# A change to a kernel

A Trainium2 kernel in Tile. Each change is traced through the code before it is run; then its result is given, and at the end why.

## The inputs

From the reference program:

~~~python
kernel_name = 'mk_adaln_ffn_d1_seqx_r4_8bed85'
~~~

The reference program's inputs, by name, type and shape:

~~~text
x: float32 [64, 64, 1024]
cond_128: float32 [64, 128]
fside_S_0: float32 [64]
L0_cond_weight: float32 [64, 16, 9]
L0_cond_c_weight: float32 [64, 128]
L0_ffn_gate: float32 [8, 16]
L0_ffn_kernel: float32 [1024, 1024]
L0_ffn_bias: float32 [1024]
L0_ffn_lora_A: float32 [16, 32, 1024]
L0_ffn_lora_B: float32 [16, 1024, 32]
L0_ffn_lora_A_shared: float32 [32, 1024]
L0_ffn_lora_B_shared: float32 [1024, 32]
~~~

## The kernel

This version passes the check below.

~~~python
from contextlib import ExitStack
import concourse.bass as bass
import concourse.tile as tile
from concourse import mybir
from concourse.masks import make_identity
from concourse._compat import with_exitstack
F32 = mybir.dt.float32
F32R = mybir.dt.float32r
ALU = mybir.AluOpType
PSUM = bass.MemoryType.PSUM
P = 128
NS, C, L = 64, 64, 1024
G, CG, OG, KW = 4, 16, 16, 9
D = 1024
NB, NL, R = 8, 16, 32
NT = NS // 2
BT = NT // NB
JB = 129
CH = ((0, 352), (352, 320), (672, 352))
CA = 1
DS = 3 * R
NBIAS = 2
AW = 8 * R
@with_exitstack
def adaln_ffn(ctx: ExitStack, tc: tile.TileContext, xt, x, tw, w0, w1, w2, la, lb, gt,
              las, lbs, cw, ct, fs, bias, out):
    nc = tc.nc
    wsrc = (w0, w1, w2)
    const = ctx.enter_context(tc.tile_pool(name="const", bufs=1))
    pcv = ctx.enter_context(tc.tile_pool(name="pcv", bufs=2, space=PSUM))
    pmm = ctx.enter_context(tc.tile_pool(name="pmm", bufs=5, space=PSUM))
    pax = ctx.enter_context(tc.tile_pool(name="pax", bufs=1, space=PSUM))
    raw = ctx.enter_context(tc.tile_pool(name="raw", bufs=4))
    dram = ctx.enter_context(tc.tile_pool(name="dram", bufs=2, space=bass.MemoryType.DRAM))
    work = ctx.enter_context(tc.tile_pool(name="work", bufs=2))
    def f32(t):
        return t.bitcast(F32)
    def hi_of(dst, src):
        nc.scalar.copy(dst, src)
    def lo_of(dst, src, hi, eng=None):
        (eng or nc.vector).tensor_tensor(dst, src, f32(hi), ALU.subtract)
    xin, xsp = {}, {}
    def load(i, parts=1):
        t = work.tile([P, G, 2, JB], F32, tag="xt", name=f"xt{i}", bufs=2)
        xin[i] = t
        n = G // parts
        return [lambda g=g: nc.sync.dma_start(t[:, g:g + n], xt[i][:, g:g + n]) for g in range(0, G, n)]
    def split(i, parts=1):
        t = xin.pop(i)
        h = work.tile([P, G, 2, JB], F32R, tag="xh", name=f"xh{i}", bufs=2)
        l = work.tile([P, G, 2, JB], F32R, tag="xl", name=f"xl{i}", bufs=2)
        n = G // parts
        xsp[i] = (h, l)
        def part(g):
            s = slice(g, g + n)
            hi_of(h[:, s], t[:, s])
            lo_of(l[:, s], t[:, s], h[:, s])
        return [lambda g=g: part(g) for g in range(0, G, n)]
    twr = work.tile([P, 2, G, P], F32, tag="v", name="twr", bufs=1)
    cwt = const.tile([P, G, P], F32, name="cwt")
    ctt = const.tile([P, NS], F32, name="ctt")
    fst = const.tile([P, G], F32, name="fst")
    gat = const.tile([P, NL, NB], F32, name="gat")
    x0 = load(0, 2)
    nc.sync.dma_start(twr[:, :, 0:2], tw[:, :, 0:2])
    x0[0]()
    nc.scalar.dma_start(ctt, ct)
    nc.scalar.dma_start(cwt, cw)
    nc.scalar.dma_start(fst, fs)
    nc.sync.dma_start(twr[:, :, 2:4], tw[:, :, 2:4])
    x0[1]()
    sar = work.tile([DS, D], F32, tag="xr", name="sar", bufs=2)
    sbr = work.tile([DS, D], F32, tag="xr", name="sbr", bufs=2)
    nc.scalar.dma_start(sar, las)
    nc.scalar.dma_start(sbr, lbs)
    nc.scalar.dma_start(gat, gt)
    th = const.tile([P, 2, G, P], F32R, name="th")
    tl = const.tile([P, 2, G, P], F32R, name="tl")
    s0 = split(0, 2)
    for n, g in enumerate((0, 2)):
        s = (slice(None), slice(None), slice(g, g + 2))
        hi_of(th[s], twr[s])
        lo_of(tl[s], twr[s], th[s])
        s0[n]()
    cadd = const.tile([P, G, NS], F32, name="cadd")
    pc = pmm.tile([P, G, NS], F32, tag="mm", name="pc")
    def context():
        for g in range(G):
            nc.tensor.matmul(pc[:, g, :], cwt[:, g, :], ctt, start=True, stop=True)
        nc.vector.tensor_tensor(cadd, pc, fst.unsqueeze(2).to_broadcast([P, G, NS]), ALU.add)
    ysp = {}
    def conv(i, parts=1):
        h, l = xsp.pop(i)
        v = work.tile([P, G, 2, P], F32, tag="v", name=f"v{i}", bufs=1)
        z = work.tile([P, 8, P], F32, tag="z", name=f"z{i}", bufs=1)
        for hf in range(2):
            ps = pcv.tile([P, 2, 2, P], F32, tag="cv", name=f"cv{i}_{hf}")
            for gg in range(2):
                g = 2 * hf + gg
                prods = [(kt, a, b) for kt in range(2) for a, b in ((th, h), (tl, h), (th, l))]
                for n, (kt, a, b) in enumerate(prods):
                    nc.tensor.matmul(ps[:, gg], a[:, kt, g, :], b[:, g, :, kt:kt + P],
                                     start=(n == 0), stop=(n == len(prods) - 1))
            if i == 0 and hf == 0:
                context()
            g0 = 2 * hf
            c = cadd[:, g0:g0 + 2, 2 * i:2 * i + 2]
            nc.vector.tensor_tensor(v[:, g0:g0 + 2], ps, c.unsqueeze(3).to_broadcast([P, 2, 2, P]), ALU.add)
            nc.vector.transpose(
                z[:, :, hf * 64:hf * 64 + 64].rearrange("p k (m o) -> p m k o", o=OG),
                v[:, g0:g0 + 2].rearrange("p g n j -> p (g n j)"))
        yh = work.tile([P, 8, P], F32R, tag="yh", name=f"yh{i}", bufs=2)
        yl = work.tile([P, 8, P], F32R, tag="yl", name=f"yl{i}", bufs=2)
        n = P // parts
        for m in range(0, P, n):
            s = (slice(None), slice(None), slice(m, m + n))
            hi_of(yh[s], z[s])
            lo_of(yl[s], z[s], yh[s])
        ysp[i] = (yh, yl)
    sa = work.tile([DS, 8, P], F32R, tag="ot", name="sa", bufs=2)
    sb = work.tile([DS, D], F32R, tag="ot", name="sb", bufs=2)
    def shared():
        for dst, src, q in ((sa.rearrange("r k p -> r (k p)"), sar, 2), (sb, sbr, 1)):
            hi_of(dst, src)
            rows = slice(q * R, q * R + R)
            lo_of(dst[rows, :], src[rows, :], dst[rows, :], nc.vector)
    wh = [const.tile([P, 8, 352], F32R, name=f"wh{c}") for c in range(3)]
    wl = [const.tile([P, 8, 352], F32R, name=f"wl{c}") for c in range(3)]
    wst = {}
    def wload(c):
        for k0 in range(0, 8, 2):
            wr = raw.tile([P, 2, CH[c][1]], F32, tag="st", name=f"wr{c}_{k0}")
            nc.sync.dma_start(wr, wsrc[c][:, k0:k0 + 2, :])
            wst[c, k0] = wr
    def fold(c, pool=()):
        c0, n = CH[c]
        for k0 in range(0, 8, 2):
            wr = wst.pop((c, k0))
            for k in (k0, k0 + 1):
                ps = pcv.tile([P, n], F32, tag="cv", name=f"pf{c}_{k}")
                nc.tensor.matmul(ps, sa[:, k, :], sb[:, c0:c0 + n], start=True, stop=True)
                nc.vector.tensor_tensor(wr[:, k - k0, :], wr[:, k - k0, :], ps, ALU.add)
            h, l = wh[c][:, k0:k0 + 2, :n], wl[c][:, k0:k0 + 2, :n]
            hi_of(h, wr)
            lo_of(l, wr, h, nc.gpsimd if k0 in pool else None)
    lora = const.tile([P, NL, 2, AW], F32, name="lora")
    def lload(w, n0, n):
        src = (la, lb)[w]
        nc.sync.dma_start(lora[:, n0:n0 + n, w, :], src[:, n0:n0 + n, :])
    bst = [const.tile([DS + NBIAS, D], F32R, name=f"bst{n}") for n in range(2)]
    eff = {}
    def mix(b, part, n, eng):
        s = (slice(None), part)
        if n == 0:
            if b not in eff:
                eff[b] = work.tile([P, 2, AW], F32, tag="eff", name=f"eff{b}", bufs=2)
            eng.tensor_scalar(eff[b][s], lora[:, 0][s], gat[:, 0, b:b + 1], None, ALU.mult)
        else:
            eng.scalar_tensor_tensor(eff[b][s], lora[:, n][s], gat[:, n, b:b + 1], eff[b][s],
                                     ALU.mult, ALU.add)
    def put_a(b):
        e = eff[b][:, 0].rearrange("p (k r) -> p k r", r=R)
        h = wh[CA][:, :, 320:352]
        hi_of(h, e)
        lo_of(wl[CA][:, :, 320:352], e, h)
    def put_b(b):
        t = work.tile([P, 2, AW], F32R, tag="bhl", name=f"bhl{b}", bufs=1)
        hi_of(t[:, 0], eff[b][:, 1])
        lo_of(t[:, 1], eff[b][:, 1], t[:, 0])
        sc = dram.tile([P, 2, AW], F32, tag="bsc", name=f"bsc{b}")
        nc.sync.dma_start(sc, f32(t))
        for q, part in enumerate((0, 1, 0)):
            nc.sync.dma_start(
                f32(bst[b % 2][q * R:q * R + R, :]).rearrange("r (c d) -> r c d", d=AW),
                sc[:, part].rearrange("(c r) d -> r c d", r=R))
    axt = [const.tile([DS + NBIAS, P], F32R, name=f"axt{n}") for n in range(2)]
    ident = const.tile([P, P], F32, name="ident")
    acc, axs, xrs, ots = {}, {}, {}, {}
    def residual(i):
        xrs[i] = work.tile([P, D], F32, tag="xr", name=f"xr{i}", bufs=2)
        nc.sync.dma_start(xrs[i], x[i * P:(i + 1) * P, :])
    def turn(i):
        pt = pax.tile([DS, P], F32, tag="ax", name=f"pt{i}")
        nc.tensor.transpose(pt, axs.pop(i).rearrange("p a r -> p (a r)"), ident)
        at = axt[i % 2]
        hi_of(at[0:DS, :], pt)
        lo_of(at[2 * R:3 * R, :], pt[2 * R:3 * R, :], at[2 * R:3 * R, :])
    def product(i, c, between=None):
        yh, yl = ysp[i]
        n = CH[c][1]
        m = n + R if c == CA else n
        ps = pmm.tile([P, 352], F32, tag="mm", name=f"mm{i}_{c}")
        acc[i, c] = ps
        for k in range(8):
            for q, (a, b) in enumerate(((yh, wh), (yh, wl), (yl, wh))):
                nc.tensor.matmul(ps[:, :m], a[:, k, :], b[c][:, k, :m],
                                 start=(k == 0 and q == 0), stop=(k == 7 and q == 2))
            if k == 3 and between:
                between()
        if c == CA:
            t = work.tile([P, 3, R], F32, tag="axs", name=f"axs{i}")
            nc.scalar.copy(t, ps[:, 320:352].unsqueeze(1).to_broadcast([P, 3, R]))
            axs[i] = t
    def finish(i, c):
        c0, n = CH[c]
        if i not in ots:
            ots[i] = work.tile([P, D], F32, tag="ot", name=f"ot{i}", bufs=2)
        ot, ps = ots[i], acc.pop((i, c))
        nc.tensor.matmul(ps[:, :n], axt[i % 2], bst[(i // BT) % 2][:, c0:c0 + n],
                         start=False, stop=True, skip_group_check=True)
        nc.vector.tensor_tensor(ot[:, c0:c0 + n], ps[:, :n], xrs[i][:, c0:c0 + n], ALU.add)
    def store(i, c0=0, n=D):
        nc.sync.dma_start(out[i * P:(i + 1) * P, c0:c0 + n], ots[i][:, c0:c0 + n])
    shared()
    wload(0)
    for f in load(1):
        f()
    lload(0, 0, 8)
    wload(2)
    lload(0, 8, 8)
    wload(1)
    lload(1, 0, 8)
    lload(1, 8, 8)
    bia = const.tile([P, 8], F32, name="bia")
    bih = const.tile([P, NBIAS, 8], F32R, name="bih")
    nc.scalar.dma_start(bia, bias)
    conv(0, 2)
    fold(0, pool=(2, 6))
    split(1)[0]()
    conv(1)
    product(0, 0)
    fold(2, pool=(0, 4))
    make_identity(nc, ident)
    for n in range(NL):
        mix(0, 0, n, nc.vector)
    product(1, 0)
    product(0, 2)
    hi_of(bih[:, 0, :], bia)
    lo_of(bih[:, 1, :], bia, bih[:, 0, :])
    for t in bst:
        for n in range(NBIAS):
            nc.sync.dma_start(f32(t[DS + n:DS + n + 1, :]).rearrange("o (p d) -> o p d", p=P), f32(bih[:, n, :]))
    for t in axt:
        nc.vector.memset(f32(t[DS:DS + NBIAS, :]), 1.0)
    residual(0)
    residual(1)
    fold(1)
    put_a(0)
    for n in range(NL):
        mix(0, 1, n, nc.vector)
    put_b(0)
    product(1, 2)
    product(0, 1)
    for f in load(2):
        f()
    split(2)[0]()
    conv(2)
    turn(0)
    product(1, 1)
    for c in range(3):
        finish(0, c)
    store(0)
    turn(1)
    both = slice(0, 2)
    for i in range(2, NT):
        if i + 1 < NT:
            for f in load(i + 1):
                f()
            split(i + 1)[0]()
            conv(i + 1)
        if i == 2:
            for c in range(3):
                finish(1, c)
            store(1)
        b = i // BT
        if i % BT == 0:
            put_a(b)
        if i % BT == 2 and b + 1 < NB:
            for n in range(NL):
                mix(b + 1, both, n, nc.vector)
            put_b(b + 1)
        residual(i)
        product(i, 1)
        product(i, 0, lambda: turn(i))
        finish(i, 1)
        finish(i, 0)
        product(i, 2)
        finish(i, 2)
        store(i)
def kernel(x, cond_128, fside_S_0, L0_cond_weight, L0_cond_c_weight, L0_ffn_gate, L0_ffn_kernel,
           L0_ffn_bias, L0_ffn_lora_A, L0_ffn_lora_B, L0_ffn_lora_A_shared, L0_ffn_lora_B_shared):
    import numpy as np
    import concourse.bacc as bacc
    from concourse.bass_utils import run_bass_kernel_spmd
    f = np.float32
    x, cond, fside, w, c_w, gate, kern, bias, lo_a, lo_b, sh_a, sh_b = (
        np.asarray(a) for a in (
            x, cond_128, fside_S_0, L0_cond_weight, L0_cond_c_weight, L0_ffn_gate, L0_ffn_kernel,
            L0_ffn_bias, L0_ffn_lora_A, L0_ffn_lora_B, L0_ffn_lora_A_shared, L0_ffn_lora_B_shared))
    xp = np.zeros((NS, C, 8 * JB), f)
    xp[:, :, 4:4 + L] = x
    xt = xp.reshape(NT, 2, G, CG, JB, 8).transpose(0, 5, 3, 2, 1, 4).reshape(NT, P, G, 2, JB)
    tw = np.zeros((8, CG, 2, G, 8, OG), f)
    wg = w.reshape(G, OG, CG, KW)
    for kt in range(2):
        for ti in range(8):
            for to in range(8):
                k = 8 * kt + ti - to
                if 0 <= k < KW:
                    tw[ti, :, kt, :, to, :] = wg[:, :, :, k].transpose(2, 0, 1)
    tw = tw.reshape(P, 2, G, P)
    wk = kern.reshape(4, 32, 4, 2, D).transpose(2, 1, 0, 3, 4).reshape(P, 8, D)
    ws = [wk[:, :, c0:c0 + n] for c0, n in CH]
    la = lo_a.reshape(NL, R, 4, 32, 4, 2).transpose(4, 3, 0, 2, 5, 1).reshape(P, NL, AW)
    lb = lo_b.reshape(NL, 4, AW, R).transpose(1, 3, 0, 2).reshape(P, NL, AW)
    gt = np.broadcast_to(gate.T.reshape(1, NL, NB), (P, NL, NB))
    las = sh_a.reshape(R, 4, 32, 4, 2).transpose(0, 1, 4, 3, 2).reshape(R, D)
    las = np.concatenate([las] * 3)
    lbs = np.concatenate([sh_b.T] * 3)
    cw = np.broadcast_to(c_w.T.reshape(P, G, 1, OG), (P, G, 8, OG)).reshape(P, G, P)
    fs = np.broadcast_to(fside.reshape(G, 1, OG), (G, 8, OG)).reshape(G, P).T
    xr = x.reshape(NT, 2, G, OG, L).transpose(0, 2, 1, 3, 4).reshape(NS * C, L)
    given = [xt, xr, tw, *ws, la, lb, gt, las, lbs, cw, cond.T, fs, bias.reshape(P, 8)]
    nc = bacc.Bacc("TRN2", target_bir_lowering=False, num_devices=1)
    arrays, args = {}, []
    for n, a in enumerate(given):
        a = np.ascontiguousarray(a)
        arrays[f"in_{n}_dram"] = a
        args.append(nc.dram_tensor(f"in_{n}_dram", a.shape, mybir.dt.from_np(a.dtype), kind="ExternalInput").ap())
    args.append(nc.dram_tensor("out_0_dram", (NS * C, D), F32, kind="ExternalOutput").ap())
    with tile.TileContext(nc) as tc:
        adaln_ffn(tc, *args)
    r = run_bass_kernel_spmd(nc, [arrays], core_ids=[0])
    return np.ascontiguousarray(
        r.results[0]["out_0_dram"].reshape(NT, G, 2, OG, L).transpose(0, 2, 1, 3, 4)).reshape(NS, C, L)
~~~

## The check

Each version is built for the chip and then run in the instruction-level simulator with its race detector on. The run must end, and the outputs must be finite and agree with the reference within bounds. A version can fail by a data race, a semaphore race, a deadlock, NaN or inf, wrong values, a read of memory that it has not written, or a refusal by the build. The simulator fills memory that was never written with NaN and refuses most reads of bytes that still belong to an earlier tile. Tile gives a tile its slot at its first write; tiles of one tag take their slots in the order in which the code first writes them, while other ready work may be reordered; a deadlock over slots is found when the kernel is built. The race detector takes semaphore waits and drains, with what follows from them, as order. Queue order serves between TensorE's matmuls and transposes, except in the row-tile case below; on another engine it does not order a compute instruction's write after an earlier compute instruction's read, whatever the distance. It also counts as data races, when nothing orders them, two engines on one PSUM bank and 32-partition quadrant, reads included; two matmuls from different row tiles of one tiling mode into one bank and quadrant; and two Pool instructions in which different Q7 cores both read or both write the same 16 partitions, the cores being counted from each operand's start partition. A wait on an engine's compute instruction covers its earlier compute instructions. Most reads of SBUF or PSUM bytes last written under another tensor's name are refused, padding included.

## Change 1, to the kernel above

~~~diff
--- before.py
+++ after.py
@@ -20,6 +20,8 @@
 CA = 1
 DS = 3 * R
 NBIAS = 2
+E = mybir.EngineType
+ORDERED = (E.PE, E.DVE, E.Activation, E.Pool, E.SP)
 AW = 8 * R
 @with_exitstack
 def adaln_ffn(ctx: ExitStack, tc: tile.TileContext, xt, x, tw, w0, w1, w2, la, lb, gt,
@@ -40,90 +42,58 @@
     def lo_of(dst, src, hi, eng=None):
         (eng or nc.vector).tensor_tensor(dst, src, f32(hi), ALU.subtract)
     xin, xsp = {}, {}
-    def load(i, parts=1):
-        t = work.tile([P, G, 2, JB], F32, tag="xt", name=f"xt{i}", bufs=2)
-        xin[i] = t
-        n = G // parts
-        return [lambda g=g: nc.sync.dma_start(t[:, g:g + n], xt[i][:, g:g + n]) for g in range(0, G, n)]
-    def split(i, parts=1):
-        t = xin.pop(i)
-        h = work.tile([P, G, 2, JB], F32R, tag="xh", name=f"xh{i}", bufs=2)
-        l = work.tile([P, G, 2, JB], F32R, tag="xl", name=f"xl{i}", bufs=2)
-        n = G // parts
-        xsp[i] = (h, l)
-        def part(g):
-            s = slice(g, g + n)
-            hi_of(h[:, s], t[:, s])
-            lo_of(l[:, s], t[:, s], h[:, s])
-        return [lambda g=g: part(g) for g in range(0, G, n)]
-    twr = work.tile([P, 2, G, P], F32, tag="v", name="twr", bufs=1)
-    cwt = const.tile([P, G, P], F32, name="cwt")
-    ctt = const.tile([P, NS], F32, name="ctt")
-    fst = const.tile([P, G], F32, name="fst")
-    gat = const.tile([P, NL, NB], F32, name="gat")
-    x0 = load(0, 2)
-    nc.sync.dma_start(twr[:, :, 0:2], tw[:, :, 0:2])
-    x0[0]()
-    nc.scalar.dma_start(ctt, ct)
-    nc.scalar.dma_start(cwt, cw)
-    nc.scalar.dma_start(fst, fs)
-    nc.sync.dma_start(twr[:, :, 2:4], tw[:, :, 2:4])
-    x0[1]()
-    sar = work.tile([DS, D], F32, tag="xr", name="sar", bufs=2)
-    sbr = work.tile([DS, D], F32, tag="xr", name="sbr", bufs=2)
-    nc.scalar.dma_start(sar, las)
-    nc.scalar.dma_start(sbr, lbs)
-    nc.scalar.dma_start(gat, gt)
+    def load(i, g=0, n=G):
+        if i not in xin:
+            xin[i] = work.tile([P, G, 2, JB], F32, tag="xt", name=f"xt{i}", bufs=2)
+        nc.sync.dma_start(xin[i][:, g:g + n], xt[i][:, g:g + n])
+    def split(i, g=0, n=G, eng=None):
+        if i not in xsp:
+            xsp[i] = [work.tile([P, G, 2, JB], F32R, tag=t, name=f"{t}{i}", bufs=2) for t in ("xh", "xl")]
+        t, (h, l) = xin[i], xsp[i]
+        s = slice(g, g + n)
+        hi_of(h[:, s], t[:, s])
+        lo_of(l[:, s], t[:, s], h[:, s], eng)
     th = const.tile([P, 2, G, P], F32R, name="th")
     tl = const.tile([P, 2, G, P], F32R, name="tl")
-    s0 = split(0, 2)
-    for n, g in enumerate((0, 2)):
-        s = (slice(None), slice(None), slice(g, g + 2))
-        hi_of(th[s], twr[s])
-        lo_of(tl[s], twr[s], th[s])
-        s0[n]()
     cadd = const.tile([P, G, NS], F32, name="cadd")
-    pc = pmm.tile([P, G, NS], F32, tag="mm", name="pc")
-    def context():
-        for g in range(G):
-            nc.tensor.matmul(pc[:, g, :], cwt[:, g, :], ctt, start=True, stop=True)
-        nc.vector.tensor_tensor(cadd, pc, fst.unsqueeze(2).to_broadcast([P, G, NS]), ALU.add)
-    ysp = {}
-    def conv(i, parts=1):
-        h, l = xsp.pop(i)
-        v = work.tile([P, G, 2, P], F32, tag="v", name=f"v{i}", bufs=1)
-        z = work.tile([P, 8, P], F32, tag="z", name=f"z{i}", bufs=1)
-        for hf in range(2):
-            ps = pcv.tile([P, 2, 2, P], F32, tag="cv", name=f"cv{i}_{hf}")
-            for gg in range(2):
-                g = 2 * hf + gg
-                prods = [(kt, a, b) for kt in range(2) for a, b in ((th, h), (tl, h), (th, l))]
-                for n, (kt, a, b) in enumerate(prods):
-                    nc.tensor.matmul(ps[:, gg], a[:, kt, g, :], b[:, g, :, kt:kt + P],
-                                     start=(n == 0), stop=(n == len(prods) - 1))
-            if i == 0 and hf == 0:
-                context()
-            g0 = 2 * hf
-            c = cadd[:, g0:g0 + 2, 2 * i:2 * i + 2]
-            nc.vector.tensor_tensor(v[:, g0:g0 + 2], ps, c.unsqueeze(3).to_broadcast([P, 2, 2, P]), ALU.add)
-            nc.vector.transpose(
-                z[:, :, hf * 64:hf * 64 + 64].rearrange("p k (m o) -> p m k o", o=OG),
-                v[:, g0:g0 + 2].rearrange("p g n j -> p (g n j)"))
-        yh = work.tile([P, 8, P], F32R, tag="yh", name=f"yh{i}", bufs=2)
-        yl = work.tile([P, 8, P], F32R, tag="yl", name=f"yl{i}", bufs=2)
-        n = P // parts
-        for m in range(0, P, n):
-            s = (slice(None), slice(None), slice(m, m + n))
-            hi_of(yh[s], z[s])
-            lo_of(yl[s], z[s], yh[s])
-        ysp[i] = (yh, yl)
+    cps, zs, ysp = {}, {}, {}
+    def conv(i, hf):
+        h, l = xsp[i]
+        ps = pcv.tile([P, 2, 2, P], F32, tag="cv", name=f"cv{i}_{hf}")
+        cps[i, hf] = ps
+        for gg in range(2):
+            g = 2 * hf + gg
+            prods = [(kt, a, b) for a, b in ((th, h), (tl, h), (th, l)) for kt in range(2)]
+            for n, (kt, a, b) in enumerate(prods):
+                nc.tensor.matmul(ps[:, gg], a[:, kt, g, :], b[:, g, :, kt:kt + P],
+                                 start=(n == 0), stop=(n == len(prods) - 1))
+    def turned(i, hf):
+        if hf == 0:
+            zs[i] = (work.tile([P, G, 2, P], F32, tag="v", name=f"v{i}", bufs=1),
+                     work.tile([P, 8, P], F32, tag="z", name=f"z{i}", bufs=1))
+        v, z = zs[i]
+        g0 = 2 * hf
+        c = cadd[:, g0:g0 + 2, 2 * i:2 * i + 2]
+        nc.vector.tensor_tensor(v[:, g0:g0 + 2], cps.pop((i, hf)),
+                                c.unsqueeze(3).to_broadcast([P, 2, 2, P]), ALU.add)
+        nc.vector.transpose(
+            z[:, :, hf * 64:hf * 64 + 64].rearrange("p k (m o) -> p m k o", o=OG),
+            v[:, g0:g0 + 2].rearrange("p g n j -> p (g n j)"))
+    def halves(i, m=0, n=P):
+        if i not in ysp:
+            ysp[i] = [work.tile([P, 8, P], F32R, tag=t, name=f"{t}{i}", bufs=2) for t in ("yh", "yl")]
+        yh, yl = ysp[i]
+        z = zs[i][1][:, :, m:m + n]
+        hi_of(yh[:, :, m:m + n], z)
+        lo_of(yl[:, :, m:m + n], z, yh[:, :, m:m + n])
+    sar = work.tile([DS, 8, P], F32, tag="xr", name="sar", bufs=2)
+    sbr = work.tile([DS, D], F32, tag="xr", name="sbr", bufs=2)
     sa = work.tile([DS, 8, P], F32R, tag="ot", name="sa", bufs=2)
     sb = work.tile([DS, D], F32R, tag="ot", name="sb", bufs=2)
-    def shared():
-        for dst, src, q in ((sa.rearrange("r k p -> r (k p)"), sar, 2), (sb, sbr, 1)):
-            hi_of(dst, src)
-            rows = slice(q * R, q * R + R)
-            lo_of(dst[rows, :], src[rows, :], dst[rows, :], nc.vector)
+    def shared(dst, src, q):
+        hi_of(dst, src)
+        rows = slice(q * R, q * R + R)
+        lo_of(dst[rows], src[rows], dst[rows], nc.gpsimd)
     wh = [const.tile([P, 8, 352], F32R, name=f"wh{c}") for c in range(3)]
     wl = [const.tile([P, 8, 352], F32R, name=f"wl{c}") for c in range(3)]
     wst = {}
@@ -132,32 +102,32 @@
             wr = raw.tile([P, 2, CH[c][1]], F32, tag="st", name=f"wr{c}_{k0}")
             nc.sync.dma_start(wr, wsrc[c][:, k0:k0 + 2, :])
             wst[c, k0] = wr
-    def fold(c, pool=()):
+    def fold(c, k0, eng=None):
         c0, n = CH[c]
-        for k0 in range(0, 8, 2):
-            wr = wst.pop((c, k0))
-            for k in (k0, k0 + 1):
-                ps = pcv.tile([P, n], F32, tag="cv", name=f"pf{c}_{k}")
-                nc.tensor.matmul(ps, sa[:, k, :], sb[:, c0:c0 + n], start=True, stop=True)
-                nc.vector.tensor_tensor(wr[:, k - k0, :], wr[:, k - k0, :], ps, ALU.add)
-            h, l = wh[c][:, k0:k0 + 2, :n], wl[c][:, k0:k0 + 2, :n]
-            hi_of(h, wr)
-            lo_of(l, wr, h, nc.gpsimd if k0 in pool else None)
+        wr = wst.pop((c, k0))
+        for k in (k0, k0 + 1):
+            ps = pcv.tile([P, n], F32, tag="cv", name=f"pf{c}_{k}")
+            nc.tensor.matmul(ps, sa[:, k, :], sb[:, c0:c0 + n], start=True, stop=True)
+            nc.vector.tensor_tensor(wr[:, k - k0, :], wr[:, k - k0, :], ps, ALU.add)
+        h, l = wh[c][:, k0:k0 + 2, :n], wl[c][:, k0:k0 + 2, :n]
+        hi_of(h, wr)
+        lo_of(l, wr, h, eng)
     lora = const.tile([P, NL, 2, AW], F32, name="lora")
+    gat = const.tile([P, NL, NB], F32, name="gat")
     def lload(w, n0, n):
-        src = (la, lb)[w]
-        nc.sync.dma_start(lora[:, n0:n0 + n, w, :], src[:, n0:n0 + n, :])
+        nc.sync.dma_start(lora[:, n0:n0 + n, w, :], (la, lb)[w][:, n0:n0 + n, :])
     bst = [const.tile([DS + NBIAS, D], F32R, name=f"bst{n}") for n in range(2)]
     eff = {}
-    def mix(b, part, n, eng):
+    def mix(b, part, ns):
         s = (slice(None), part)
-        if n == 0:
-            if b not in eff:
-                eff[b] = work.tile([P, 2, AW], F32, tag="eff", name=f"eff{b}", bufs=2)
-            eng.tensor_scalar(eff[b][s], lora[:, 0][s], gat[:, 0, b:b + 1], None, ALU.mult)
-        else:
-            eng.scalar_tensor_tensor(eff[b][s], lora[:, n][s], gat[:, n, b:b + 1], eff[b][s],
-                                     ALU.mult, ALU.add)
+        if b not in eff:
+            eff[b] = work.tile([P, 2, AW], F32, tag="eff", name=f"eff{b}", bufs=2)
+        for n in ns:
+            if n == 0:
+                nc.vector.tensor_scalar(eff[b][s], lora[:, 0][s], gat[:, 0, b:b + 1], None, ALU.mult)
+            else:
+                nc.vector.scalar_tensor_tensor(eff[b][s], lora[:, n][s], gat[:, n, b:b + 1], eff[b][s],
+                                               ALU.mult, ALU.add)
     def put_a(b):
         e = eff[b][:, 0].rearrange("p (k r) -> p k r", r=R)
         h = wh[CA][:, :, 320:352]
@@ -179,28 +149,26 @@
     def residual(i):
         xrs[i] = work.tile([P, D], F32, tag="xr", name=f"xr{i}", bufs=2)
         nc.sync.dma_start(xrs[i], x[i * P:(i + 1) * P, :])
+    def product(i, c, ks=range(8)):
+        yh, yl = ysp[i]
+        n = CH[c][1]
+        m = n + R if c == CA else n
+        if ks[0] == 0:
+            acc[i, c] = pmm.tile([P, 352], F32, tag="mm", name=f"mm{i}_{c}")
+        ps = acc[i, c]
+        for k in ks:
+            for q, (a, b) in enumerate(((yh, wh), (yh, wl), (yl, wh))):
+                nc.tensor.matmul(ps[:, :m], a[:, k, :], b[c][:, k, :m],
+                                 start=(k == 0 and q == 0), stop=(k == 7 and q == 2))
+    def lora_out(i):
+        axs[i] = work.tile([P, 3, R], F32, tag="axs", name=f"axs{i}")
+        nc.scalar.copy(axs[i], acc[i, CA][:, 320:352].unsqueeze(1).to_broadcast([P, 3, R]))
     def turn(i):
         pt = pax.tile([DS, P], F32, tag="ax", name=f"pt{i}")
         nc.tensor.transpose(pt, axs.pop(i).rearrange("p a r -> p (a r)"), ident)
         at = axt[i % 2]
         hi_of(at[0:DS, :], pt)
         lo_of(at[2 * R:3 * R, :], pt[2 * R:3 * R, :], at[2 * R:3 * R, :])
-    def product(i, c, between=None):
-        yh, yl = ysp[i]
-        n = CH[c][1]
-        m = n + R if c == CA else n
-        ps = pmm.tile([P, 352], F32, tag="mm", name=f"mm{i}_{c}")
-        acc[i, c] = ps
-        for k in range(8):
-            for q, (a, b) in enumerate(((yh, wh), (yh, wl), (yl, wh))):
-                nc.tensor.matmul(ps[:, :m], a[:, k, :], b[c][:, k, :m],
-                                 start=(k == 0 and q == 0), stop=(k == 7 and q == 2))
-            if k == 3 and between:
-                between()
-        if c == CA:
-            t = work.tile([P, 3, R], F32, tag="axs", name=f"axs{i}")
-            nc.scalar.copy(t, ps[:, 320:352].unsqueeze(1).to_broadcast([P, 3, R]))
-            axs[i] = t
     def finish(i, c):
         c0, n = CH[c]
         if i not in ots:
@@ -211,82 +179,157 @@
         nc.vector.tensor_tensor(ot[:, c0:c0 + n], ps[:, :n], xrs[i][:, c0:c0 + n], ALU.add)
     def store(i, c0=0, n=D):
         nc.sync.dma_start(out[i * P:(i + 1) * P, c0:c0 + n], ots[i][:, c0:c0 + n])
-    shared()
+    twr = work.tile([P, 2, G, P], F32, tag="v", name="twr", bufs=1)
+    cwt = const.tile([P, G, P], F32, name="cwt")
+    ctt = const.tile([P, NS], F32, name="ctt")
+    fst = const.tile([P, G], F32, name="fst")
+    bia = const.tile([P, 8], F32, name="bia")
+    bih = const.tile([P, NBIAS, 8], F32R, name="bih")
+    for g in (0, 2):
+        nc.scalar.dma_start(twr[:, :, g:g + 2], tw[:, :, g:g + 2])
+        load(0, g, 2)
+    nc.gpsimd.dma_start(ctt, ct)
+    nc.gpsimd.dma_start(cwt, cw)
+    nc.gpsimd.dma_start(fst, fs)
+    nc.gpsimd.dma_start(gat, gt)
+    nc.gpsimd.dma_start(bia, bias)
+    for t in axt:
+        nc.gpsimd.memset(f32(t[DS:DS + NBIAS, :]), 1.0)
+    make_identity(nc, ident)
+    nc.sync.dma_start(sar, las)
+    nc.sync.dma_start(sbr, lbs)
+    load(1)
     wload(0)
-    for f in load(1):
-        f()
+    wload(2)
     lload(0, 0, 8)
-    wload(2)
     lload(0, 8, 8)
     wload(1)
+    load(2)
     lload(1, 0, 8)
     lload(1, 8, 8)
-    bia = const.tile([P, 8], F32, name="bia")
-    bih = const.tile([P, NBIAS, 8], F32R, name="bih")
-    nc.scalar.dma_start(bia, bias)
-    conv(0, 2)
-    fold(0, pool=(2, 6))
-    split(1)[0]()
-    conv(1)
-    product(0, 0)
-    fold(2, pool=(0, 4))
-    make_identity(nc, ident)
-    for n in range(NL):
-        mix(0, 0, n, nc.vector)
-    product(1, 0)
-    product(0, 2)
+    residual(0)
+    for g in (0, 2):
+        s = (slice(None), slice(None), slice(g, g + 2))
+        hi_of(th[s], twr[s])
+        lo_of(tl[s], twr[s], th[s])
+        split(0, g, 2)
+    conv(0, 0)
+    pc = pmm.tile([P, G, NS], F32, tag="mm", name="pc")
+    for g in range(G):
+        nc.tensor.matmul(pc[:, g, :], cwt[:, g, :], ctt, start=True, stop=True)
+    nc.vector.tensor_tensor(cadd, pc, fst.unsqueeze(2).to_broadcast([P, G, NS]), ALU.add)
+    shared(sa, sar, 2)
+    shared(sb, sbr, 1)
+    conv(0, 1)
+    turned(0, 0)
+    turned(0, 1)
+    split(1, 0, 2)
+    halves(0, 0, 64)
+    halves(0, 64, 64)
+    split(1, 2, 2)
+    conv(1, 0)
+    turned(1, 0)
+    fold(0, 0, nc.gpsimd)
+    conv(1, 1)
+    turned(1, 1)
+    product(0, 0, range(0, 2))
+    fold(0, 2, nc.gpsimd)
+    product(0, 0, range(2, 4))
+    halves(1)
+    fold(0, 4, nc.gpsimd)
+    product(0, 0, range(4, 6))
+    fold(0, 6, nc.gpsimd)
+    product(0, 0, range(6, 8))
+    fold(2, 0, nc.gpsimd)
+    product(1, 0, range(0, 3))
+    fold(2, 2, nc.gpsimd)
+    product(1, 0, range(3, 6))
+    fold(2, 4, nc.gpsimd)
+    product(1, 0, range(6, 8))
+    product(0, 2, range(0, 3))
+    fold(2, 6, nc.gpsimd)
+    product(0, 2, range(3, 8))
+    mix(0, 0, range(0, 8))
+    fold(1, 0, nc.gpsimd)
+    product(1, 2, range(0, 2))
+    fold(1, 2, nc.gpsimd)
+    product(1, 2, range(2, 4))
+    mix(0, 0, range(8, 16))
+    fold(1, 4)
+    product(1, 2, range(4, 6))
+    put_a(0)
+    fold(1, 6)
+    product(1, 2, range(6, 8))
+    split(2)
     hi_of(bih[:, 0, :], bia)
     lo_of(bih[:, 1, :], bia, bih[:, 0, :])
     for t in bst:
         for n in range(NBIAS):
             nc.sync.dma_start(f32(t[DS + n:DS + n + 1, :]).rearrange("o (p d) -> o p d", p=P), f32(bih[:, n, :]))
-    for t in axt:
-        nc.vector.memset(f32(t[DS:DS + NBIAS, :]), 1.0)
-    residual(0)
+    product(0, 1)
+    lora_out(0)
+    mix(0, 1, range(0, 16))
+    put_b(0)
     residual(1)
-    fold(1)
-    put_a(0)
-    for n in range(NL):
-        mix(0, 1, n, nc.vector)
-    put_b(0)
-    product(1, 2)
-    product(0, 1)
-    for f in load(2):
-        f()
-    split(2)[0]()
-    conv(2)
+    conv(2, 0)
     turn(0)
+    conv(2, 1)
+    turned(2, 0)
+    turned(2, 1)
     product(1, 1)
+    lora_out(1)
     for c in range(3):
         finish(0, c)
     store(0)
+    load(3)
+    halves(2)
     turn(1)
+    split(3)
     both = slice(0, 2)
+    done = {}
     for i in range(2, NT):
+        b = i // BT
+        if i + 2 < NT:
+            load(i + 2)
+        residual(i)
         if i + 1 < NT:
-            for f in load(i + 1):
-                f()
-            split(i + 1)[0]()
-            conv(i + 1)
+            conv(i + 1, 0)
+            conv(i + 1, 1)
         if i == 2:
             for c in range(3):
                 finish(1, c)
             store(1)
-        b = i // BT
+        if i + 1 < NT:
+            turned(i + 1, 0)
+            turned(i + 1, 1)
+            halves(i + 1)
         if i % BT == 0:
             put_a(b)
-        if i % BT == 2 and b + 1 < NB:
-            for n in range(NL):
-                mix(b + 1, both, n, nc.vector)
-            put_b(b + 1)
-        residual(i)
+        if i + 2 < NT:
+            split(i + 2)
         product(i, 1)
-        product(i, 0, lambda: turn(i))
+        lora_out(i)
+        product(i, 0, range(0, 4))
+        turn(i)
+        product(i, 0, range(4, 8))
         finish(i, 1)
         finish(i, 0)
+        if b + 1 < NB:
+            n0, n1 = done.get(b, 0), NL * (i % BT + 1) // BT
+            mix(b + 1, both, range(n0, n1))
+            done[b] = n1
+            if n1 == NL:
+                put_b(b + 1)
         product(i, 2)
         finish(i, 2)
         store(i)
+    last = {}
+    nosync = mybir.DependencyInfo(mybir.DependencyClass.NoSync, mybir.DependencyReason.DATA)
+    for ins in list(nc.cur_bb.bb.instructions):
+        if ins.engine in ORDERED:
+            if ins.engine in last:
+                tc.add_manual_dep(ins, last[ins.engine].name, nosync, reason="issue order")
+            last[ins.engine] = ins
 def kernel(x, cond_128, fside_S_0, L0_cond_weight, L0_cond_c_weight, L0_ffn_gate, L0_ffn_kernel,
            L0_ffn_bias, L0_ffn_lora_A, L0_ffn_lora_B, L0_ffn_lora_A_shared, L0_ffn_lora_B_shared):
     import numpy as np
~~~

### Trace

1. Hunks in diff order.
 - Constants: adds `ORDERED`, five engines.
 - `load`/`split`/`conv` are rewritten, with `turned` and `halves` split out (tags `xt`, `xh`, `xl`, `cv`, `v`, `z`, `yh`, `yl`). `sar` becomes `[DS, 8, P]`. `shared` moves its subtract to `nc.gpsimd`.
 - `fold` takes one `k0` and an engine (tags `st`, `cv`). `mix` takes a range.
 - `product` takes `ks`. `lora_out` is split off (tags `mm`, `axs`).
 - The prologue is reordered: constants load on the Pool queue, and `load(2)` and `residual(0)` come early.
 - The main loop is reordered, with `mix` spread over four iterations.
 - A closing loop chains each engine's instructions with NoSync edges through `tc.add_manual_dep`.
 - The pool lines are untouched: `pcv` 2, `pmm` 5 and `pax` 1 fill the eight PSUM banks.

2. New operands. `nc.sync.dma_start(sar, las)` has a destination of `[96, 8, 128]` and a source of `[96, 1024]`. Does the shape difference refuse the build? Both hold 98,304 elements in the same row order. The existing DMA into `bst` pairs `[1, 128, 8]` with `[128, 8]`, so unequal ranks are accepted there, though the non-unit dims agree in that case. The printed lines do not settle this one; it stays a small build risk. `shared` on Pool touches partitions 64–95 and 32–63 of SBUF tiles, with no PSUM operand. The `axt` memset starts at partition 96 in SBUF. `fold` on Pool reads `wr` and `h`, both SBUF; the PSUM add stays on `nc.vector`. The Trainium skill (PSUM) forbids Pool only in PSUM, so these engine choices are legal.

3. First writers. `cadd` is written after `conv(0, 0)` and before `turned(0, 0)` reads it. `gat` comes from the Pool queue before `mix`. `ident` is built before `turn(0)`. `axt` rows 96–97 come from the memset, and rows 0–95 from `turn`. `wh[1][:, :, 320:352]` is written by `put_a(0)` before `product(0, 1)`. Each reader has its writer earlier under the same name.

4. The closing loop. For each engine in `ORDERED`, every instruction in `nc.cur_bb.bb.instructions` gets an edge with `last[ins.engine]`. PE, DVE, Activation, Pool and SP instructions must then be scheduled in code order within each engine. Code before the change left ready work free to move. Question: does any engine's code order put a first write ahead of the release that frees its slot? The tags `xt`, `st`, `xr`, `ot`, `xh`, `yh`, `v`, `cv` and `mm` are walked below.

5. SP tags.
 - `xt`, 2 slots: `load(2)` waits for `split(0)`, which is later in code but on Activation and DVE and needs only earlier loads. No cycle.
 - `st`, 4 slots: the four tiles of `wload(2)` wait for `fold(0, 0..6)`, whose data was issued earlier on SP. `wload(1)` waits for `fold(2, ...)`, which needs `wload(2)`. `mix(0, 0, range(0, 8))` needs `lload(0, 0, 8)`, which SP reaches once `fold(0, 6)` has freed the last slot; that fold is earlier on DVE. No cycle.
 - `xr`, 2 slots: `residual(0)` takes the slot of `sar` and `residual(1)` that of `sbr`, both last read in `shared`. In the loop, `residual(i)` follows `finish(i - 2, ...)`. No cycle.

6. Other SBUF tags. `ot`, 2 slots: `sa` and `sb` are last read in `fold(1, 6)`, before `finish(0, 0)` writes `ot0`. `xh`, 2 slots: `split(2)` replaces `xh0`, last read in `conv(0, 1)`; `split(3)` follows `conv(1, 1)`. `yh`, 2 slots: `halves(2)` replaces `yh0`, last read by `product(0, 1)`; `halves(3)` in trip i = 2 replaces `yh1`, last read by `product(1, 1)`. `v`, one slot: `twr` is read before `turned(0, 0)`. All close.

7. `cv`, 2 slots. `conv(0, 0)` and `conv(0, 1)` hold both, and `turned(0, 0)` and `turned(0, 1)` free them before `conv(1, 0)`. Then `cv1_0` is freed by `turned(1, 0)` before `fold(0, 0)` issues. Its two `pf` tiles are drained by DVE, then `conv(1, 1)`. In trip i, the pair of `conv(i + 1, ...)` is drained by `turned`. Trip i = 2 has `finish(1, c)` between them on DVE, needing no `cv` slot. Closed.

8. `mm`, 5 slots, by first writes on PE:
 - `pc` takes slot 1, freed by the `cadd` add.
 - Then `mm0_0`, `mm1_0`, `mm0_2`, `mm1_2` and `mm0_1` are first written in that order.
 - At `product(0, 1)` the five live tiles are `mm0_0`, `mm1_0`, `mm0_2`, `mm1_2` and `mm0_1`; the slot of `pc` has been reused.
 - Next among `mm` tiles is `product(1, 1)`, which executes `acc[i, c] = pmm.tile([P, 352], F32, tag="mm", ...)` for `mm1_1`, the sixth.

 Which of the five can be released by then? Each `mm{i}_{c}` is last accessed in `finish(i, c)`, by `nc.tensor.matmul(ps[:, :n], axt[i % 2], ...)` and the DVE add after it. `for c in range(3): finish(0, c)` stands after `product(1, 1)` and `lora_out(1)`. `finish(1, c)` stands in trip i = 2. No release precedes the sixth first write in code order.

9. Does anything other than PE release one of them? `finish(0, 0)` begins with a PE matmul. Under the edges of step 4, that matmul comes after all 24 matmuls of `product(1, 1)`. The first of those needs a slot, and the slot needs the `finish(0, ...)` matmul. That is a cycle. Before the change the code had `product(1, 1)` ahead of `finish(0, c)` too, but the `finish(0, ...)` matmuls depended on `turn(0)`, `bst` and `mm0_c`, not on `product(1, 1)`, so they could move ahead. The edges remove that freedom. Read the other way round, an edge that makes the earlier instruction wait for the later one would set the chain against the data dependences, which is also a cycle.

10. The main loop briefly. Trip i = 2 needs `finish(1, ...)` to drain before `product(2, 1)`; at most three accumulators are then live, within five. The overflow is confined to the prologue.

11. Weighing: the `sar` shape (step 2) is a possible refusal with no printed rule behind it. The slot cycle on `mm` is certain under the pinned PE order: six accumulators, five banks, and the freeing matmul behind the waiting one. The scheduler should find it while the kernel is built, before any race or value can appear. Forecast: deadlock.

Verdict before the run: it deadlocks (chance of passing: 5 in 100).

### Result

The version deadlocked.

~~~text
DeadlockException: Deadlock detected!
Tile mm1_1_567 (needed by I-568, InstMatmult from kernel.py::161) is waiting for a slot of tag 'mm' of pool 'pmm' (bufs=5); all of that tag's slots are held by mm0_0_257, mm0_1_478, mm0_2_359, mm1_0_318, mm1_2_409.
If the tiles on a line above must be live at the same time, raise bufs= for their tag or give some of them another tag.
  line 374, in kernel: with tile.TileContext(nc) as tc:
~~~

## Trying a fix

Steps 8 and 9 found it: I-568 wants mm1_1 while five mm0/mm1 tiles hold bufs=5, so finish(0, c) must precede product(1, 1). A second possible slip: the partition-96 memset and shared's partition-64 subtract moved to Pool, where make_identity's other cores write those partitions.

~~~diff
--- before.py
+++ after.py
@@ -94,5 +94,5 @@
         hi_of(dst, src)
         rows = slice(q * R, q * R + R)
-        lo_of(dst[rows], src[rows], dst[rows], nc.gpsimd)
+        lo_of(dst[rows], src[rows], dst[rows], nc.vector)
     wh = [const.tile([P, 8, 352], F32R, name=f"wh{c}") for c in range(3)]
     wl = [const.tile([P, 8, 352], F32R, name=f"wl{c}") for c in range(3)]
@@ -195,5 +195,5 @@
     nc.gpsimd.dma_start(bia, bias)
     for t in axt:
-        nc.gpsimd.memset(f32(t[DS:DS + NBIAS, :]), 1.0)
+        nc.vector.memset(f32(t[DS:DS + NBIAS, :]), 1.0)
     make_identity(nc, ident)
     nc.sync.dma_start(sar, las)
@@ -277,8 +277,8 @@
     turned(2, 0)
     turned(2, 1)
+    for c in range(3):
+        finish(0, c)
     product(1, 1)
     lora_out(1)
-    for c in range(3):
-        finish(0, c)
     store(0)
     load(3)
~~~

The finish(0, c) matmuls need only turn(0), put_b(0), the biases and residual(0), all earlier in code. They free three slots, so mm1_1 fits beside mm1_0 and mm1_2; later trips hold at most three accumulators. Remaining Pool instructions all start at partition 0. The moved subtracts and memsets add only DVE instructions whose inputs arrive early. What remains open is how the NoSync chain meets real same-engine dependences, and the sar shape. Chance of passing: 79 in 100.

The patched version passed the check.

The pass confirms that draining three accumulators before `product(1, 1)` cures the deadlock; the patched version was not run on a chip. The Pool hunks are not shown to be needed: no run showed a race there, and the claim guesses at `make_identity`'s unprinted lines. They give up `shared`'s subtract and the `axt` memset on Pool. "need only" is false: the matmuls also accumulate into `mm0_c` and read the memset rows, while `residual(0)` feeds the add. "must precede" is too strict for all three: one `finish(0, c)` ahead of `product(1, 1)` frees the single slot that `mm1_1` needs. `finish(0, c)` could also stand right after `turn(0)`.

## Why change 1 failed

The rule that decides the case: each of the five slots of tag `mm` is held until its tile's last access, here in `finish`, and the closing loop keeps TensorE in code order, so the tile's `finish` matmul must stand before the first write needing the slot. It comes from the code and the message. The starting kernel has the same code order without these edges; ready work could likely move ahead there.

On a chip. The build stops while the instructions are being ordered, so no program exists and nothing reaches a chip.

The trace in hindsight. The forecast was right, and by the true cause. Steps 8 and 9 decided it: the order of first writes, the five holders and the 24 matmuls of `product(1, 1)` hold.

Step 2 left open whether `nc.sync.dma_start(sar, las)` would be refused for its shapes. The patched version keeps the line and passes, so the doubt is settled. Step 2 also calls the Pool choices legal after weighing only access to PSUM; it did not weigh the check's rule on Q7 cores.

Step 1 says that `mix` is spread over four iterations. That fails for `b = 0`, where the loop starts at i = 2 and the work falls in trips 2 and 3. Step 10 overstates its need: three tiles of `i = 1` leave two slots, so `product(2, 1)` would fit before `finish(1, ...)`. Neither point touches the deadlock.

Step 9 also weighed edges pointing the other way. The patched version keeps the same loop and passes, which rules that reading out. That at least one `finish(0, c)` matmul moved ahead of `product(1, 1)` in the starting kernel follows from its pass, since `mm1_1` needs one of the five slots there too; that all three did is likely, not shown by a run.

To carry over. When a change pins each engine to code order, walk each tag's first writes in that order and count the live tiles against `bufs`: the release of a slot must not wait, directly or through other instructions and their pinned order, for the first write that needs the slot.
